# A change to a kernel

A Trainium2 kernel in raw Bass. Each change is traced through the code before it is run; then its result is given, and at the end why.

## The inputs

From the reference program:

~~~python
kernel_name = 'mk_seq_postln_d1_jaxref_r4_feef26'
_drawn_inputs = setup_inputs
def setup_inputs(seed: int=0):
    np.random.seed(seed)
    _w = jnp.asarray
    def _L0_attn_setup():
        import jax, jax.numpy as jnp
        import numpy as np
        B, N, C = (8, 1024, 256)
        key = jax.random.key(seed)
        k1, k2, k3 = jax.random.split(key, 3)
        x = jax.random.normal(k1, (B, N, C), dtype=jnp.float32)
        w_qkv = jax.random.normal(k2, (3 * C, C), dtype=jnp.float32) * C ** (-0.5)
        w_conv1 = jax.random.normal(k3, (C,), dtype=jnp.float32) * C ** (-0.5)
        return {'x': x, 'w_qkv': w_qkv, 'w_conv1': w_conv1}
    _L0_attn_in = _L0_attn_setup()
    def _L0_ffn_setup():
        import jax, jax.numpy as jnp
        import numpy as np
        D = 256
        H = 192
        E = 8
        K = 2
        NS = 2
        ROUTE_SCALE = 1.0
        def _gated_mlp(x, w1, w2):
            h = x @ w1.T
            y, g = jnp.split(h, 2, axis=-1)
            return y * jax.nn.silu(g) @ w2.T
        key = jax.random.key(seed)
        ks = jax.random.split(key, 6)
        s = 0.02
        return {'x': jax.random.normal(ks[0], (2, 256, D), jnp.float32), 'gate_w': jax.random.normal(ks[1], (E, D), jnp.float32) * s, 'W1': jax.random.normal(ks[2], (E, 2 * H, D), jnp.float32) * s, 'W2': jax.random.normal(ks[3], (E, D, H), jnp.float32) * s, 'Ws1': jax.random.normal(ks[4], (2 * NS * H, D), jnp.float32) * s, 'Ws2': jax.random.normal(ks[5], (D, NS * H), jnp.float32) * s}
    _L0_ffn_in = _L0_ffn_setup()
    _d = {'L0_attn_x': _L0_attn_in['x'], 'L0_attn_w_qkv': _L0_attn_in['w_qkv'], 'L0_attn_w_conv1': _L0_attn_in['w_conv1'], 'L0_ffn_gate_w': _L0_ffn_in['gate_w'], 'L0_ffn_W1': _L0_ffn_in['W1'], 'L0_ffn_W2': _L0_ffn_in['W2'], 'L0_ffn_Ws1': _L0_ffn_in['Ws1'], 'L0_ffn_Ws2': _L0_ffn_in['Ws2']}
    _x0 = _d['L0_attn_x']
    _d['L0_attn_x'] = jax.random.normal(jax.random.fold_in(jax.random.key(seed), 1), (2, 2048, 256), dtype=_x0.dtype)
    del _x0
    return _d
def setup_inputs(seed=0):
    import zlib
    import numpy as np
    out = dict(_drawn_inputs(seed))
    spreads = {}
    factors = {'L0_ffn_gate_w': 8.0,
     'L0_ffn_W1': 8.0,
     'L0_ffn_W2': 8.0,
     'L0_ffn_Ws1': 2.875,
     'L0_ffn_Ws2': 2.794}
    for name, (base, spread) in spreads.items():
        noise = np.random.default_rng([zlib.crc32(name.encode()), seed]).standard_normal(out[name].shape)
        drawn = base * np.exp(spread * noise) if base else spread * noise
        out[name] = jnp.asarray(drawn.astype(out[name].dtype))
    for name, factor in factors.items():
        out[name] = (out[name] * factor).astype(out[name].dtype)
    return out
~~~

## The kernel

This version passes the check below. Parts that the changes do not touch are left out, as marked.

~~~python
from contextlib import ExitStack
import numpy as np
import concourse.bass as bass
import concourse.mybir as mybir
F32 = mybir.dt.float32
F32R = mybir.dt.float32r
I32 = mybir.dt.int32
ALU = mybir.AluOpType
ACT = mybir.ActivationFunctionType
AX = mybir.AxisListType
RMAX = bass.bass_isa.ReduceOp.max
RADD = bass.bass_isa.ReduceOp.add
P = 128
B, N, C = 2, 2048, 256
TB = N // P
NT = B * TB
KC = C // P
E, K, H = 8, 2, 192
F = 2 * H
HS = 384
MC = HS // P
G = 4
GT = G * P
NG = NT // G
NP = NG // 2
EPS = 1e-5
SCALE = float(C) ** -0.5
CAP = B * N + P
BLOCKS = (K * B * N + E * (P - 1)) // P
NBK = -(-BLOCKS // 4) * 4
# ... lines 31 to 40 stand in the diff
        def sem(name):
            return ctx.enter_context(nc.semaphore(name))
        def pair(name):
            return [sem(f"{name}_even"), sem(f"{name}_odd")]
        xs = sb("xs", [P, NT, C])
        w1hi, w1lo = (sb(f"w1{n}", [P, E, KC, F], F32R) for n in ("hi", "lo"))
        w2hi, w2lo = (sb(f"w2{n}", [P, E, C], F32R) for n in ("hi", "lo"))
# ... lines 48 to 54 stand in the diff
        stage = sb("stage", [P, 2, 3072])
        bxhi, bxlo = ([sb(f"bx{n}{i}", [P, KC, P], F32R) for i in range(2)] for n in ("hi", "lo"))
        bhhi = [sb(f"bhhi{i}", [P, 2, P], F32R) for i in range(2)]
        bhlo = [sb(f"bhlo{i}", [P, P], F32R) for i in range(2)]
# ... lines 59 to 65 left out
        agent = sb("agent", [P, B, TB])
        tok = sb("tok", [P, B, TB])
        tok2 = sb("tok2", [P, B, TB])
        lv = sb("lv", [P, B, TB])
        att = sb("att", [P, C])
        small = sb("small", [P, B, 8])
        bst = sb("bst", [P, G, 6])
        mv = sb("mv", [P, NT, 2])
        rstd = sb("rstd", [P, NT])
        rn = sb("rn", [P, 3, TB])
        fmv = sb("fmv", [P, G, 2])
# ... lines 77 to 100 stand in the diff
        wq = mix[:, 0, :].rearrange("p (k c) -> p k c", k=KC)
        wv = mix[:, 1, :].rearrange("p (k c) -> p k c", k=KC)
# ... lines 103 to 117 stand in the diff
        agentf = agent[:].rearrange("p b t -> p (b t)")
        lvf = lv[:].rearrange("p b t -> p (b t)")
        bank_x, bank_y, bank_h, bank_t = banks[0:2], banks[2:4], banks[4:6], banks[6:8]
        s_x = [sem(f"x_loaded{n}") for n in range(2 * B)]
        s_wq, s_wkv, s_gate = sem("wq_loaded"), sem("wkv_loaded"), sem("gate_loaded")
        s_raw = [sem(f"raw_loaded{n}") for n in range(5)]
        s_whi, s_wlo, s_gset = sem("weights_hi"), sem("weights_lo"), sem("gate_split")
        s_mem, s_set = sem("cleared"), sem("constants")
        s_pad = sem("padding_written")
        s_dve, s_pe, s_act, s_pool = sem("att_vector"), sem("att_tensor"), sem("att_scalar"), sem("att_pool")
        s_ag, s_lv, s_add, s_stat, s_agg = sem("agent"), sem("token_logits"), sem("att_added"), sem("ln1_sums"), sem("ln1_stats")
        s_x2, s_xtp, s_xhi, s_xt = sem("x2"), sem("x2t_psum"), sem("x2t_hi"), sem("x2t")
        s_lg, s_sh, s_ex, s_m = sem("logits"), sem("logits_shifted"), sem("exps"), sem("chosen")
        s_pos, s_slot, s_sc = sem("positions"), sem("slots"), pair("scattered")
        (s_lsum, s_lmax, s_esum, s_rcp, s_score, s_top8, s_idx, s_sel, s_place, s_tmp) = (
            sem(f"route_{n}") for n in ("logits", "max", "sum", "reciprocal", "scores", "top8", "index", "masks",
                                        "places", "terms"))
        s_h = [sem(f"hidden_psum{m}") for m in range(MC)]
        s_sg = [sem(f"silu{m}") for m in range(MC)]
        s_pr = [sem(f"product{m}") for m in range(MC)]
        s_hhi = [sem(f"hidden_hi{m}") for m in range(MC)]
        s_ht = sem("hidden")
        s_z = [sem(f"shared_psum{u}") for u in range(2)]
        s_zev = [sem(f"shared_added{u}") for u in range(2)]
# ... lines 142 to 153 stand in the diff
        s_fin, s_out, s_tick = sem("ln2_ready"), pair("out_stored"), sem("wait_taken")
        block = ctx.enter_context(nc.Block())
        NEWTON = ("std_rcp", "square", "times_var", "newton", "rstd")
        DVE = ["tok_shift0", "tok_shift1", "g0", "max0", "tok_rcp0", "tok_rcp1", "tok0", "tok1", "sum_rcp0", "att0", "g1",
               "col0", "lmax0", "lneg0", "psum_rcp0", "max1", "sum_rcp1", "att1", "col1", "lmax1", "lneg1", "psum_rcp1",
               "s0", *(n + "0" for n in NEWTON), "s1", *(n + "1" for n in NEWTON)]
        PE = ["g0", "logits0", "g1", "col0", "r0", "logits1", "col1", "r1", "s0", "value0", "s1", "value1"]
        SCALAR = ["tok_exp0", "tok_exp1", "exp0", "p0", "exp1", "p1", "std0", "value1", "std1"]
# ... lines 162 to 170 left out
        def sl(start, size=1):
            return slice(start, start + size) if isinstance(start, int) else bass.ds(start, size)
        def groups(eng, body):
# ... lines 174 to 178 left out
            for n in (NG - 1, NG):
                body(n, (n - 1) % 2)
        def later(n, by=1):
            return not isinstance(n, int) or n > by
        def more(n):
            return not isinstance(n, int) or n < NG
        def nth(n, of, k):
            return (n - 1) * of + k + 1
        def blocks(eng, step, each_four=None):
            def static(j):
                def at(d):
                    b = j + d
                    return (b // 2 + 1, b % 2, b // 4 + 1, b % 4) if 0 <= b < NBK else None
                return at
            for j in range(-AHEAD, 8):
                step(static(j))
            with eng.Fori(2, NBK // 4 - 1) as i:
# ... lines 196 to 198 left out
                def count(times, off):
# ... lines 200 to 208 left out
        def pad_regions(eng, experts):
            eng.wait_ge(s_mem, 2)
            eng.wait_ge(s_ends, 1)
            for e in experts:
                r = eng.value_load(zrow[0:1, e:e + 1], min_val=0, max_val=ROWS - P)
                eng.dma_start(rows_in[bass.ds(r, P), :], clear[:]).then_inc(s_pad, 16)
# ... lines 215 to 228 left out
        def _(sp):
            sp.dma_start(wq, w_qkv[0:C].rearrange("(k p) c -> p k c", p=P)).then_inc(s_wq, 16)
            sp.dma_start(wcol[:], w_conv).then_inc(s_wq, 16)
            for n in range(2 * B):
                half = slice(n % 2 * TB // 2, (n % 2 + 1) * TB // 2)
                sp.dma_start(xs[:, n * TB // 2:(n + 1) * TB // 2, :],
                             x[n // 2].rearrange("(p j) c -> p j c", j=TB)[:, half, :]).then_inc(s_x[n], 16)
            sp.dma_start(wkvt, w_kv_t.rearrange("(k p) c -> p k c", p=P)).then_inc(s_wkv, 16)
            sp.dma_start(wv, w_qkv[2 * C:3 * C].rearrange("(k p) c -> p k c", p=P)).then_inc(s_wkv, 16)
            sp.dma_start(gatef[:], gate_t.rearrange("(k p) e -> p k e", p=P)).then_inc(s_gate, 16)
            sp.dma_start(RAW[0][:, 0:S1].rearrange("p (k f) -> p k f", k=KC),
                         ws1_t.rearrange("(k p) f -> p k f", p=P)).then_inc(s_raw[0], 16)
            sp.dma_start(RAW[0][:, S1:].rearrange("p (m c) -> p m c", m=MC),
                         ws2_t.rearrange("(m p) c -> p m c", p=P)).then_inc(s_raw[0], 16)
            for n in range(2):
                if n == 1:
                    sp.wait_ge(s_whi, SPLIT[0])
                    sp.wait_ge(s_wlo, SPLIT[0])
                for e in range(4):
                    sp.dma_start(RAW[1 + n].rearrange("p (e k f) -> p e k f", e=4, k=KC)[:, e],
                                 w1_t[4 * n + e].rearrange("(k p) f -> p k f", p=P)).then_inc(s_raw[1 + n], 16)
            sp.wait_ge(s_whi, SPLIT[1])
            sp.wait_ge(s_wlo, SPLIT[1])
            sp.dma_start(RAW[3].rearrange("p (e c) -> p e c", e=E),
                         w2_t[:, 0:P].rearrange("e p c -> p e c")).then_inc(s_raw[3], 16)
            sp.wait_ge(s_whi, SPLIT[2])
            sp.wait_ge(s_wlo, SPLIT[2])
            for n in range(2):
                sp.dma_start(RAW[4][n * HR:(n + 1) * HR].rearrange("p (e c) -> p e c", e=E),
                             w2_t[:, P:H].rearrange("e p c -> p e c")).then_inc(s_raw[4], 16)
            sp.wait_ge(s_mem, 2)
            for n in range(IDLE):
                sp.dma_start(rows_in[E * CAP + n * P:E * CAP + (n + 1) * P, :], clear[:]).then_inc(s_pad, 16)
            pad_regions(sp, range(0, E // 2))
            for n in range(2):
                sp.wait_ge(s_sc[n], 16 * K * G * NP)
            sp.wait_ge(s_pad, 16 * (IDLE + E))
            sp.wait_ge(s_tbl, 1)
            sp.wait_ge(s_whi, SPLIT[4])
            sp.wait_ge(s_wlo, SPLIT[4])
# ... lines 269 to 292 stand in the diff
        def _(pool):
            pool.memset(ones[:], 1.0).then_inc(s_mem, 1)
            pool.memset(ident[:], 0.0)
# ... lines 296 to 302 stand in the diff
            pool.affine_select(out=tri[:], in_=tri[:], compare_op=ALU.is_gt, fill=0.0, base=0,
                               pattern=[[1, P]], channel_multiplier=-1)
# ... lines 305 to 310 stand in the diff
                for m, (dst, src) in enumerate(LO[n]):
                    pool.wait_ge(s_whi, SPLIT[n])
                    pool.tensor_tensor(dst, src, HI[n][m][0].bitcast(F32), ALU.subtract).then_inc(s_wlo, 1)
            for n in range(3):
                low(n)
            for b in range(B):
# ... lines 317 to 321 left out
            for q in range(NG):
                pool.wait_ge(s_slot, q + 1)
                for t in range(G):
                    for k in range(K):
# ... lines 326 to 342 stand in the diff
                act.wait_ge(s_raw[n], 16 * dmas)
                for dst, src in HI[n]:
                    act.activation(dst, src, ACT.Copy).then_inc(s_whi, 1)
            def channel_exp(b):
# ... lines 347 to 349 left out
                act.activation(att[:], banks[2][:, b * C:(b + 1) * C], ACT.Exp, bias=small[:, b, 0:1],
# ... lines 351 to 355 left out
            def std(b):
                act.wait_ge(s_agg, NP * (b + 1))
                act.activation(rn[:, 0, :], mv[:, b * TB:(b + 1) * TB, 1], ACT.Sqrt, bias=epst[:]).then_inc(s_act, 1)
            high(0, 2)
            for b in range(B):
# ... lines 361 to 371 left out
            def rows_hi(n):
                if later(n):
# ... lines 374 to 377 left out
            def group(n, par):
# ... lines 379 to 381 left out
                for m in range(MC):
                    buf = (par + m) % 2
                    act.wait_ge(s_h[m], n)
                    act.activation(sg[buf], banks[5 + 2 * buf][:], ACT.Silu).then_inc(s_sg[m], 1)
                    if m == 0 and later(n):
                        act.wait_ge(s_z[1], n - 1)
                    act.wait_ge(s_pr[m], n)
                    act.activation(hthi[:, m, :], prod[buf], ACT.Copy).then_inc(s_hhi[m], 1)
                if more(n):
                    rows_hi(n + 1)
                    if isinstance(n, int) and n == 2:
# ... lines 393 to 397 left out
            act.activation(att[:], banks[3][:, C:2 * C], ACT.Copy).then_inc(s_act, 1)
# ... lines 399 to 401 left out
            def step(at):
                if rows := at(1):
                    c, par, _, _ = rows
                    act.wait_ge(s_bxp[par], c)
                    act.activation(bxhi[par][:].rearrange("p k t -> p (k t)"), bank_x[par][:, 0:C],
                                   ACT.Copy).then_inc(s_bxhi[par], 1)
                if now := at(0):
                    c, par, _, _ = now
                    act.wait_ge(s_bh[par], c)
                    act.activation(bsg[par], bank_h[par][:, H:F], ACT.Silu).then_inc(s_bsg[par], 1)
                if hidden := at(-1):
                    c, par, _, _ = hidden
                    act.wait_ge(s_bhp[par], c)
                    act.activation(bhhi[par][:].rearrange("p k t -> p (k t)"), bank_t[par][:, 0:2 * P],
                                   ACT.Copy).then_inc(s_bhhi[par], 1)
                if result := at(-2):
# ... lines 418 to 424 stand in the diff
            with act.Fori(1, NG + 1) as n:
                act.wait_ge(s_var, n)
                act.activation(frn[:, 0, :], fmv[:, :, 1], ACT.Sqrt, bias=epst[:]).then_inc(s_std, 1)
        @block.tensor
        def _(pe):
            pe.wait_ge(s_wq, 32)
            pe.wait_ge(s_dve, 1)
            for k in range(KC):
                mm = pe.matmul(banks[0][:, 0:C], wide[:, 0, k * P:(k + 1) * P], wq[:, k, :],
                               start=(k == 0), stop=(k == KC - 1))
            mm.then_inc(s_pe, 1)
            def weighted_sum(bank, b, weight):
                for k in range(KC):
                    for t in range(TB):
                        mm = pe.matmul(bank[:, 8 * b + k:8 * b + k + 1], xs[:, b * TB + t, k * P:(k + 1) * P],
                                       weight[:, b, t:t + 1], start=(t == 0), stop=(t == TB - 1))
                return mm
            def with_matrix(row, spread, matrix):
                for k in range(KC):
                    mm = pe.matmul(row, spread[:, k * P:(k + 1) * P], matrix(k), start=(k == 0), stop=(k == KC - 1))
                return mm
            def channel_sums(b):
                pe.wait_ge(s_ag, TB * (b + 1))
                weighted_sum(banks[1], b, agent).then_inc(s_pe, 1)
            def channel_logits(b):
                pe.wait_ge(s_dve, dve(b, "g"))
                pe.wait_ge(s_wkv, 32)
                with_matrix(banks[2][:, b * C:(b + 1) * C], wide[:, 1 + b], lambda k: wkvt[:, k, 0:C]).then_inc(s_pe, 1)
            def column_and_r(b):
# ... lines 454 to 459 left out
                with_matrix(banks[4][:, b * C:(b + 1) * C], wide[:, 1 + b], lambda k: wv[:, k, :]).then_inc(s_pe, 1)
# ... lines 461 to 463 left out
            def value(b, row, spread):
                pe.wait_ge(s_dve, dve(b, "s"))
                with_matrix(row, spread, lambda k: wkvt[:, k, C:2 * C]).then_inc(s_pe, 1)
# ... lines 467 to 484 left out
            def places(n):
# ... lines 486 to 491 left out
                pe.matmul(banks[2][:, 64:64 + G * E].rearrange("p (t e) -> p t e", t=G), ones[:],
                          seen[:].unsqueeze(1).broadcast_to([P, G, E]), start=False, stop=True).then_inc(s_pos, 1)
            def group(n, par):
# ... lines 495 to 504 left out
                for m in range(MC):
                    buf = (par + m) % 2
                    if m == 2:
                        pe.wait_ge(s_pr[0], n)
                    elif later(n):
                        pe.wait_ge(s_pr[m + 1], n - 1)
                        if m == 0:
                            pe.wait_ge(s_zev[0], n - 1)
# ... lines 513 to 522 left out
                else:
                    pe.wait_ge(s_slot, NG)
                    pe.matmul(banks[2][:, 128:128 + E], ones[:], seen[:], start=True, stop=True).then_inc(s_cnt, 1)
                pe.wait_ge(s_pr[1], n)
                for u, bank in enumerate((banks[4 + 2 * (1 - par)], banks[3])):
                    if u == 1 and later(n):
                        pe.wait_ge(s_zev[1], n - 1)
# ... lines 530 to 542 left out
            pe.wait_ge(s_tbl, 1)
            pe.wait_ge(s_zev[1], NG)
# ... lines 545 to 555 left out
            def step(at):
                if rows := at(1):
                    c, par, quad, buf = rows
                    pe.wait_ge(s_ld[buf], 16 * quad)
# ... lines 560 to 562 left out
                if now := at(0):
                    c, par, _, buf = now
# ... lines 565 to 577 left out
                if result := at(-2):
                    c, par, _, buf = result
                    e = expert(c, par, (buf + 2) % 4)
                    pe.wait_ge(s_bht[par], c)
                    if not (isinstance(c, int) and c == 1):
                        pe.wait_ge(s_byev[par], c - 1)
# ... lines 584 to 588 left out
                    mm.then_inc(s_by[par], 1)
            blocks(pe, step, load_experts)
        @block.vector
        def _(vec):
            def spread(dst, col, scale):
                for k in range(KC):
                    ins = vec.tensor_scalar(dst[:, k * P:(k + 1) * P], ones[:], col[:, k:k + 1], scale, ALU.mult, ALU.mult)
                return ins
            vec.wait_ge(s_wq, 32)
            vec.wait_ge(s_mem, 1)
            spread(wide[:, 0, :], wcol, 1.0).then_inc(s_dve, 1)
            def dots(row, dst, b, done):
                for t in range(b * TB, (b + 1) * TB):
                    if t % (TB // 2) == 0:
                        vec.wait_ge(s_x[t // (TB // 2)], 16)
# ... lines 604 to 607 left out
            def tok_shift(b):
                vec.wait_ge(s_ag, TB * (b + 1))
                vec.tensor_tensor(tok2[:, b, :], agent[:, b, :], agent[:, b, :], ALU.subtract).then_inc(s_dve, 1)
            def spread_sums(b):
                vec.wait_ge(s_pe, pe_at(b, "g"))
                spread(wide[:, 1 + b, :], banks[1][:, 8 * b:8 * b + KC], SCALE).then_inc(s_dve, 1)
# ... lines 614 to 617 left out
            def channel_softmax(b):
# ... lines 619 to 621 left out
                vec.tensor_scalar(att[0:1, :], att[0:1, :], small[0:1, b, 7:8], None, ALU.mult).then_inc(s_dve, 1)
            def spread_column(b):
                vec.wait_ge(s_pe, pe_at(b, "col"))
                spread(wide[:, 1 + b, :], banks[3][:, 8 * b:8 * b + KC], 1.0).then_inc(s_dve, 1)
            def token_logits(b):
                vec.wait_ge(s_pe, pe_at(b, "r"))
                dots(banks[4][:, b * C:(b + 1) * C], lvf, b, s_lv)
                vec.wait_ge(s_lv, TB * (b + 1))
                vec.tensor_reduce(small[:, b, 2:3], lv[:, b, :], AX.X, ALU.max).then_inc(s_dve, 1)
                vec.wait_ge(s_pool, pool_at(b, "max"))
                vec.tensor_scalar(small[:, b, 4:5], small[:, b, 3:4], -1.0, None, ALU.mult).then_inc(s_dve, 1)
# ... lines 633 to 638 left out
            def add_attention(g, row):
                for t in range(g * G, (g + 1) * G):
                    ins = vec.scalar_tensor_tensor(xs[:, t, :], row, tokf[:, t:t + 1], xs[:, t, :], ALU.mult, ALU.add)
                ins.then_inc(s_add, 1)
                vec.wait_ge(s_add, g + 1)
                for t in range(G):
                    ins = vec.bn_stats(bst[:, t, :], xs[:, g * G + t, :])
                ins.then_inc(s_stat, 1)
                vec.wait_ge(s_stat, g + 1)
                for t in range(G):
                    ins = vec.bn_aggr(mv[:, g * G + t, :], bst[:, t, :])
                ins.then_inc(s_agg, 1)
            def inverse_std(b):
                var = mv[:, b * TB:(b + 1) * TB, 1]
# ... lines 653 to 655 left out
                vec.tensor_tensor(rn[:, 2, :], rn[:, 1, :], rn[:, 1, :], ALU.mult).then_inc(s_dve, 1)
                vec.wait_ge(s_dve, dve(b, "square"))
                vec.scalar_tensor_tensor(rn[:, 2, :], var, EPS, rn[:, 2, :], ALU.add, ALU.mult).then_inc(s_dve, 1)
                vec.wait_ge(s_dve, dve(b, "times_var"))
                vec.tensor_scalar(rn[:, 2, :], rn[:, 2, :], -0.5, 1.5, ALU.mult, ALU.add).then_inc(s_dve, 1)
                vec.wait_ge(s_dve, dve(b, "newton"))
                vec.tensor_tensor(rstd[:, b * TB:(b + 1) * TB], rn[:, 1, :], rn[:, 2, :], ALU.mult).then_inc(s_dve, 1)
                vec.wait_ge(s_dve, dve(b, "rstd"))
            vec.wait_ge(s_pe, 1)
            for b in range(B):
                dots(banks[0][:, 0:C], agentf, b, s_ag)
# ... lines 667 to 670 left out
            vec.tensor_tensor(gate[:, :, 1, :], gatef[:], gate[:, :, 0, :].bitcast(F32), ALU.subtract).then_inc(s_gset, 1)
            spread_sums(0)
            channel_max(0)
            for b in range(B):
                vec.wait_ge(s_act, act_at(b, "tok_exp"))
                vec.reciprocal(tok2[:, b, :], tok[:, b, :]).then_inc(s_dve, 1)
            for b in range(B):
                vec.wait_ge(s_dve, dve(b, "tok_rcp"))
                vec.tensor_tensor(tok[:, b, :], tok[:, b, :], tok2[:, b, :], ALU.mult).then_inc(s_dve, 1)
# ... lines 680 to 687 left out
            spread_value(0, wide[:, 1])
            vec.wait_ge(s_pe, pe_at(0, "value"))
            for g in range(NP):
                add_attention(g, banks[6][:, 0:C])
            inverse_std(0)
            vec.wait_ge(s_set, 1)
            def normalise(n, par):
                tile = (n - 1) * G if isinstance(n, int) else vec.snap((n - 1) * G)
# ... lines 696 to 702 stand in the diff
                for k in range(KC):
# ... lines 704 to 710 stand in the diff
                vec.wait_ge(s_lsum, n)
                vec.tensor_reduce(r4[:, 0], rt[:, 0], AX.X, ALU.max).then_inc(s_lmax, 1)
                vec.wait_ge(s_lmax, n)
                vec.tensor_tensor(rt[:, 1], rt[:, 0], r4[:, 0].unsqueeze(2).broadcast_to([P, G, E]),
                                  ALU.subtract).then_inc(s_sh, 1)
                vec.wait_ge(s_ex, n)
                vec.tensor_reduce(r4[:, 1], rt[:, 2], AX.X, ALU.add).then_inc(s_esum, 1)
                vec.wait_ge(s_esum, n)
                vec.reciprocal(r4[:, 2], r4[:, 1]).then_inc(s_rcp, 1)
                vec.wait_ge(s_rcp, n)
                vec.tensor_tensor(rt[:, 3], rt[:, 2], r4[:, 2].unsqueeze(2).broadcast_to([P, G, E]),
                                  ALU.mult).then_inc(s_score, 1)
                vec.wait_ge(s_score, n)
                vec.sem_inc(s_tick, 1)
                for t in range(G):
                    ins = vec.max(m8[:, t, :], rt[:, 3, t, :])
                ins.then_inc(s_top8, 1)
                vec.wait_ge(s_top8, n)
                vec.sem_inc(s_tick, 1)
                for t in range(G):
                    ins = vec.max_index(i8[:, t, :], m8[:, t, :], rt[:, 3, t, :])
                ins.then_inc(s_idx, 1)
                vec.tensor_copy(top[:, sl(tile, G), :], m8[:, :, 0:K])
                vec.wait_ge(s_idx, n)
                for k in range(K):
# ... lines 736 to 742 stand in the diff
                vec.wait_ge(s_pos, n)
                vec.tensor_tensor(rt[:, 8], banks[2][:, 64:64 + G * E].rearrange("p (t e) -> p t e", t=G),
                                  ebase[:].unsqueeze(1).broadcast_to([P, G, E]), ALU.add).then_inc(s_place, 1)
                vec.tensor_reduce(rt[:, 4, 0, :], rt[:, 7].rearrange("p t e -> p e t"), AX.X, ALU.add)
                vec.wait_ge(s_place, n)
                for k in range(K):
                    ins = vec.tensor_tensor(rt[:, 5 + k], rt[:, 5 + k], rt[:, 8], ALU.mult)
                ins.then_inc(s_tmp, 1)
                vec.wait_ge(s_tmp, n)
                vec.tensor_tensor(seen[:], seen[:], rt[:, 4, 0, :], ALU.add)
                for k in range(K):
                    with nc.allow_low_precision(reason="row numbers below 2**24: exact"):
                        ins = vec.tensor_reduce(slot[:, sl(tile, G), k:k + 1], rt[:, 5 + k], AX.X, ALU.add)
                ins.then_inc(s_slot, 1)
            steps = [0]
            def table(ins):
# ... lines 759 to 772 stand in the diff
                vec.memset(unit, 1.0)
                table(vec.tensor_copy(count, banks[2][:, 128:128 + E]))
                vec.tensor_tensor(zrow[:], count[0:1, :], ebase[0:1, :], ALU.add).then_inc(s_ends, 1)
                table(vec.tensor_tensor(over, thr[:].unsqueeze(1).broadcast_to([P, E, NT]),
# ... lines 777 to 794 stand in the diff
                    table(vec.scalar_tensor_tensor(pack[:], pack[:], float(E), near[k], ALU.mult, ALU.add))
# ... lines 796 to 802 stand in the diff
                        slots(n, tile)
                    vec.wait_ge(s_sg[m], n)
                    vec.tensor_tensor(prod[buf], banks[4 + 2 * buf][:], sg[buf], ALU.mult).then_inc(s_pr[m], 1)
                    vec.wait_ge(s_hhi[m], n)
                    vec.tensor_tensor(htlo[:, m, :], prod[buf], hthi[:, m, :].bitcast(F32), ALU.subtract).then_inc(s_ht, 1)
                    if m == 0 and more(n):
                        if isinstance(n, int) and n == 1:
# ... lines 810 to 814 left out
                    block_table()
                for u, bank in enumerate((banks[4 + 2 * (1 - par)], banks[3])):
                    if isinstance(n, int) and n <= 2:
                        vec.wait_ge(s_act, act_at(1, "value"))
# ... lines 819 to 838 stand in the diff
                    vec.wait_ge(s_bxhi[par], c)
                    vec.tensor_tensor(bxlo[par][:].rearrange("p k t -> p (k t)"), bank_x[par][:, 0:C],
                                      bxhi[par][:].rearrange("p k t -> p (k t)").bitcast(F32),
                                      ALU.subtract).then_inc(s_bx[par], 1)
                if now := at(0):
                    c, par, _, _ = now
                    vec.wait_ge(s_bsg[par], c)
                    vec.tensor_tensor(bprod[par][:, 0:H], bank_h[par][:, 0:H], bsg[par], ALU.mult)
                    vec.tensor_tensor(bprod[par][:, H:2 * P], bank_h[par][:, P:H], bsg[par][:, P:H],
                                      ALU.mult).then_inc(s_bpr[par], 1)
                if hidden := at(-1):
                    c, par, _, _ = hidden
                    vec.wait_ge(s_bhhi[par], c)
                    vec.tensor_tensor(bhlo[par][:], bank_t[par][:, 0:P], bhhi[par][:, 0, :].bitcast(F32), ALU.subtract)
                    vec.tensor_tensor(bhhi[par][HR:P, 1, :], bank_t[par][HR:P, P:2 * P],
                                      bhhi[par][HR:P, 1, :].bitcast(F32), ALU.subtract).then_inc(s_bht[par], 1)
# ... lines 855 to 869 stand in the diff
                for t in range(G):
                    ins = vec.bn_stats(bst[:, t, :], z[:, t, :])
                ins.then_inc(s_bst, 1)
                vec.wait_ge(s_bst, n)
                vec.sem_inc(s_tick, 1)
                for t in range(G):
                    ins = vec.bn_aggr(fmv[:, t, :], bst[:, t, :])
                ins.then_inc(s_var, 1)
# ... lines 878 to 880 left out
                vec.tensor_tensor(frn[:, 2, :], frn[:, 1, :], frn[:, 1, :], ALU.mult).then_inc(s_n[1], 1)
                vec.wait_ge(s_n[1], n)
                vec.scalar_tensor_tensor(frn[:, 2, :], fmv[:, :, 1], EPS, frn[:, 2, :], ALU.add, ALU.mult).then_inc(s_n[2], 1)
                vec.wait_ge(s_n[2], n)
                vec.tensor_scalar(frn[:, 2, :], frn[:, 2, :], -0.5, 1.5, ALU.mult, ALU.add).then_inc(s_n[3], 1)
                vec.wait_ge(s_n[3], n)
                vec.tensor_tensor(frn[:, 3, :], frn[:, 1, :], frn[:, 2, :], ALU.mult).then_inc(s_n[4], 1)
                vec.wait_ge(s_n[4], n)
                for t in range(G):
                    ins = vec.tensor_scalar(z[:, t, :], z[:, t, :], fmv[:, t, 0:1], frn[:, 3, t:t + 1], ALU.subtract,
                                            ALU.mult)
                ins.then_inc(s_fin, 1)
            groups(vec, final)
def kernel(**inputs):
# ... lines 895 to 899 left out
    arrays = {
        "x": laid("L0_attn_x"),
        "w_qkv": laid("L0_attn_w_qkv"),
        "w_kv_t": np.ascontiguousarray(np.transpose(inputs["L0_attn_w_qkv"])[:, C:]),
# ... lines 904 to 910 left out
    args = [nc.dram_tensor(n, a.shape, mybir.dt.from_np(a.dtype), kind="ExternalInput").ap() for n, a in arrays.items()]
    out = nc.dram_tensor("out", (B, N, C), F32, kind="ExternalOutput").ap()
# ... lines 913 to 915 left out
~~~

## The check

Each version is built for the chip and then run in the instruction-level simulator with its race detector on. The run must end, and the outputs must be finite and agree with the reference within bounds. A version can fail by a data race, a semaphore race, a deadlock, NaN or inf, wrong values, a read of memory that it has not written, or a refusal by the build. The simulator fills memory that was never written with NaN and refuses most reads of bytes that still belong to an earlier tile.

## Change 1, to the kernel above

~~~diff
--- before.py
+++ after.py
@@ -31,10 +31,12 @@
 AHEAD = 3
 IDLE = 8
 ROWS = E * CAP + IDLE * P
+CX = C + 2
+DUMMY = K * B * N
 HR = H - P
 def post_norm_layer(nc, x, w_qkv, w_kv_t, w_conv, gate_t, w1_t, w2_t, ws1_t, ws2_t, out):
-    rows_in = nc.dram_tensor("rows_in", [ROWS, C], F32, kind="Internal").ap()
-    rows_out = nc.dram_tensor("rows_out", [NBK * P, C], F32, kind="Internal").ap()
+    rows_in = nc.dram_tensor("rows_in", [ROWS, CX], F32, kind="Internal").ap()
+    rows_out = nc.dram_tensor("rows_out", [DUMMY + K * P, C], F32, kind="Internal").ap()
     with ExitStack() as ctx:
         def sb(name, shape, dt=F32):
             return ctx.enter_context(nc.sbuf_tensor(name, shape, dt))
@@ -48,7 +50,7 @@
         w2rhi, w2rlo = (sb(f"w2r{n}", [P, E, C], F32R) for n in ("hi", "lo"))
         ws1hi, ws1lo = (sb(f"ws1{n}", [P, KC, 2 * HS], F32R) for n in ("hi", "lo"))
         ws2hi, ws2lo = (sb(f"ws2{n}", [P, MC, C], F32R) for n in ("hi", "lo"))
-        x2 = [sb(f"x2_{n}", [P, G, C]) for n in range(2)]
+        x2 = [sb(f"x2_{n}", [P, G, CX]) for n in range(2)]
         xthi, xtlo = (sb(f"xt{n}", [P, KC, GT], F32R) for n in ("hi", "lo"))
         hthi, htlo = (sb(f"ht{n}", [P, MC, GT], F32R) for n in ("hi", "lo"))
         mix = sb("mix", [P, 4, GT])
@@ -77,24 +79,24 @@
         frn = sb("frn", [P, 4, G])
         top = sb("top", [P, NT, K])
         slot = sb("slot", [P, NT, K], I32)
-        eid = sb("eid", [P, NT, K])
-        place = sb("place", [P, NT, K], I32)
+        twice = sb("twice", [P, NT])
+        place = sb("place", [P, NBK], I32)
         rt = sb("rt", [P, 9, G, E])
         r4 = sb("r4", [P, 3, G])
         seen = sb("seen", [P, E])
         ebase = sb("ebase", [P, E])
-        jota = sb("jota", [1, NBK])
+        jota = sb("jota", [P, NBK])
         thr = sb("thr", [P, NT])
-        te = sb("te", [1, 2, NBK])
+        te = sb("te", [P, 2, NBK])
         tc = sb("tc", [P, 6, E])
-        clear = sb("clear", [P, C])
+        clear = sb("clear", [P, CX])
         m8 = sb("m8", [P, G, 8])
         i8 = sb("i8", [P, G, 8], mybir.dt.uint32)
         eota = sb("eota", [P, E])
         zrow = sb("zrow", [1, E], I32)
         brow = sb("brow", [1, NBK], I32)
         bexp = sb("bexp", [1, NBK], I32)
-        bexpf = sb("bexpf", [1, NBK])
+        bexpf = sb("bexpf", [P, NBK])
         pack = sb("pack", [1, NBK // 4 - 1])
         packed = sb("packed", [1, NBK // 4 - 1], I32)
         banks = [ctx.enter_context(nc.psum_tensor(f"bank{n}", [P, 512], F32)) for n in range(8)]
@@ -103,15 +105,15 @@
         wkvt = mix[:, 2:4, :]
         sg = [mix[:, n, :] for n in range(2)]
         prod = [mix[:, 2 + n, :] for n in range(2)]
-        wide = x2[0]
-        junk = x2[1]
+        wide = x2[0][:, :, 0:C]
+        junk = x2[1][:, :, 0:C]
         flat = stage[:, 0, :]
-        xg = [flat[:, n * C:(n + 1) * C] for n in range(4)]
-        bsg = [flat[:, 1024 + n * H:1024 + (n + 1) * H] for n in range(2)]
-        bprod = [flat[:, 1408 + n * 2 * P:1408 + (n + 1) * 2 * P] for n in range(2)]
-        by = [flat[:, 1920 + n * C:1920 + (n + 1) * C] for n in range(4)]
-        got = [[stage[:, k, n * G * C:(n + 1) * G * C].rearrange("p (t c) -> p t c", t=G) for n in range(2)]
-               for k in range(K)]
+        xg = [flat[:, n * CX:(n + 1) * CX] for n in range(4)]
+        bsg = [flat[:, 1040 + n * H:1040 + (n + 1) * H] for n in range(2)]
+        bprod = [flat[:, 1424 + n * 2 * P:1424 + (n + 1) * 2 * P] for n in range(2)]
+        by = [flat[:, 1936 + n * C:1936 + (n + 1) * C] for n in range(4)]
+        got = [stage[:, n, 0:G * K * C].rearrange("p (t k c) -> p t k c", t=G, k=K) for n in range(2)]
+        summed = [mix[:, 2 * n:2 * n + 2, :].rearrange("p a (t c) -> p (a t) c", c=C) for n in range(2)]
         mvf = mv[:].rearrange("p t s -> p (t s)")
         topf = top[:].rearrange("p t k -> p (t k)")
         tokf = tok[:].rearrange("p b t -> p (b t)")
@@ -142,12 +144,13 @@
         s_cnt, s_tb, s_tbl, s_pack = (sem("counts"), sem("table_steps"), sem("block_table"),
                                        sem("experts_packed"))
         s_ends = sem("ends_of_regions")
-        s_place_out = sem("result_places")
+        s_to = sem("block_places")
         s_ld = [sem(f"rows_loaded{n}") for n in range(4)]
         s_bxp, s_bxhi, s_bx = pair("rows_t_psum"), pair("rows_t_hi"), pair("rows_t")
         s_bh, s_bsg, s_bpr = pair("expert_hidden"), pair("expert_silu"), pair("expert_product")
         s_bhp, s_bhhi, s_bht = pair("expert_ht_psum"), pair("expert_ht_hi"), pair("expert_ht")
-        s_by, s_byev, s_st = pair("expert_out"), pair("expert_row"), pair("rows_stored")
+        s_by, s_byev = pair("expert_out"), pair("expert_row")
+        s_st = [sem(f"rows_stored{n}") for n in range(4)]
         s_got, s_first, s_sum = pair("gathered"), sem("first_added"), sem("summed")
         s_bst, s_var, s_std = sem("ln2_sums"), sem("ln2_stats"), sem("ln2_std")
         s_n = [sem(f"ln2_newton{n}") for n in range(5)]
@@ -269,24 +272,27 @@
             def step(at):
                 if load := at(AHEAD):
                     c, par, quad, buf = load
+                    if not (isinstance(quad, int) and quad == 1):
+                        sp.wait_ge(s_to, (quad - 2) * 4 + buf + 1)
                     if not (isinstance(c, int) and c <= 2):
                         sp.wait_ge(s_bxp[par], c - 2)
                     r = sp.value_load(brow[0:1, block_id(c, par)], min_val=0, max_val=ROWS - P)
                     sp.dma_start(xg[buf], rows_in[bass.ds(r, P), :]).then_inc(s_ld[buf], 16)
-                store = at(-2)
-                if store and store[1] == 1:
-                    c, par, quad, buf = store
-                    for n in range(2):
-                        sp.wait_ge(s_byev[n], c)
-                    sp.dma_start(rows_out[sl((c - 1) * 2 * P, 2 * P), :].rearrange("(n p) c -> p n c", n=2),
-                                 flat[:, 1920 + (buf - 1) * C:1920 + (buf + 1) * C].rearrange("p (n c) -> p n c", n=2)
-                                 ).then_inc(s_st[buf // 2], 16)
             blocks(sp, step)
-            for q in range(NG):
-                sp.wait_ge(s_fin, q + 1)
-                n = q * G
-                sp.dma_start(out[n // TB].rearrange("(p j) c -> p j c", j=TB)[:, n % TB:n % TB + G, :],
-                             got[0][q % 2]).then_inc(s_out[q % 2], 16)
+            for n in range(4):
+                sp.wait_ge(s_st[n], 16 * (NBK // 4))
+            tokens = rows_out[0:DUMMY].rearrange("(b p j k) c -> b p j k c", b=B, p=P, k=K)
+            for q in range(NG + 2):
+                if q < NG:
+                    if q >= 2:
+                        sp.wait_ge(s_sum, q - 1)
+                    n = q * G
+                    sp.dma_start(got[q % 2], tokens[n // TB][:, n % TB:n % TB + G]).then_inc(s_got[q % 2], 16)
+                if q >= 2:
+                    sp.wait_ge(s_fin, q - 1)
+                    n = (q - 2) * G
+                    sp.dma_start(out[n // TB].rearrange("(p j) c -> p j c", j=TB)[:, n % TB:n % TB + G, :],
+                                 summed[q % 2]).then_inc(s_out[q % 2], 16)
             for par in range(2):
                 sp.wait_ge(s_out[par], 16 * NP)
         @block.gpsimd
@@ -296,7 +302,9 @@
             pool.memset(epst[:], EPS)
             pool.memset(seen[:], 0.0)
             pool.memset(tri[:], 1.0)
-            pool.memset(clear[:], 0.0).then_inc(s_mem, 1)
+            pool.memset(clear[:, 0:C], 0.0)
+            pool.iota(clear[:, C:CX], [[0, 2]], base=DUMMY, channel_multiplier=K,
+                      allow_small_or_imprecise_dtypes=True).then_inc(s_mem, 1)
             pool.wait_ge(s_mem, 2)
             pool.affine_select(out=ident[:], in_=ident[:], compare_op=ALU.not_equal, fill=1.0, base=0,
                                pattern=[[-1, P]], channel_multiplier=1)
@@ -305,6 +313,8 @@
             pool.iota(ebase[:], [[CAP, E]], base=0, channel_multiplier=0, allow_small_or_imprecise_dtypes=True)
             pool.iota(eota[:], [[1, E]], base=0, channel_multiplier=0, allow_small_or_imprecise_dtypes=True)
             pool.iota(jota[:], [[1, NBK]], base=0, channel_multiplier=0, allow_small_or_imprecise_dtypes=True)
+            pool.iota(twice[:], [[K * N, B], [K, TB]], base=0, channel_multiplier=K * TB,
+                      allow_small_or_imprecise_dtypes=True)
             pool.iota(thr[:], [[P, NT]], base=0, channel_multiplier=0,
                       allow_small_or_imprecise_dtypes=True).then_inc(s_set, 1)
             def low(n):
@@ -326,17 +336,16 @@
                         pool.indirect_dma_start(
                             rows_in[0:E * CAP, :], bass.IndirectOffsetOnAxis(slot[:, q * G + t, k:k + 1], 0),
                             x2[q % 2][:, t, :], None).then_inc(s_sc[q % 2], 16)
-            for n in range(2):
-                pool.wait_ge(s_st[n], 16 * (NBK // 4))
-            pool.wait_ge(s_place_out, 1)
-            for q in range(NG):
-                if q >= 2:
-                    pool.wait_ge(s_out[q % 2], 16 * (q // 2))
-                for t in range(G):
-                    for k in range(K):
-                        pool.indirect_dma_start(
-                            got[k][q % 2][:, t, :], None, rows_out[:, :],
-                            bass.IndirectOffsetOnAxis(place[:, q * G + t, k:k + 1], 0)).then_inc(s_got[q % 2], 16)
+            pool.wait_ge(s_tbl, 1)
+            for j in range(NBK):
+                buf = j % 4
+                pool.wait_ge(s_ld[buf], 16 * (j // 4 + 1))
+                pool.tensor_scalar(place[:, j:j + 1], xg[buf][:, C + 1:CX], bexpf[:, j:j + 1], xg[buf][:, C:C + 1],
+                                   ALU.is_equal, ALU.add).then_inc(s_to, 1)
+                pool.wait_ge(s_to, j + 1)
+                pool.wait_ge(s_byev[j % 2], j // 2 + 1)
+                pool.indirect_dma_start(rows_out[:, :], bass.IndirectOffsetOnAxis(place[:, j:j + 1], 0), by[buf],
+                                        None).then_inc(s_st[buf], 16)
         @block.scalar
         def _(act):
             def high(n, dmas):
@@ -418,7 +427,7 @@
                     c, par, quad, buf = result
                     act.wait_ge(s_by[par], c)
                     if not (isinstance(quad, int) and quad == 1):
-                        act.wait_ge(s_st[buf // 2], 16 * (quad - 1))
+                        act.wait_ge(s_st[buf], 16 * (quad - 1))
                     act.activation(by[buf], bank_y[par][:, 0:C], ACT.Copy).then_inc(s_byev[par], 1)
             blocks(act, step)
             act.preload_act_table(ACT.Sqrt)
@@ -696,7 +705,7 @@
                 if later(n, 2):
                     vec.wait_ge(s_sc[par], (n - 1 - par) * (16 * K * G // 2))
                 for t in range(G):
-                    ins = vec.tensor_scalar(x2[par][:, t:t + 1, :], xs[:, sl(tile + t), :], mvf[:, sl(2 * (tile + t))],
+                    ins = vec.tensor_scalar(x2[par][:, t:t + 1, 0:C], xs[:, sl(tile + t), :], mvf[:, sl(2 * (tile + t))],
                                             rstd[:, sl(tile + t)], ALU.subtract, ALU.mult)
                 ins.then_inc(s_x2, 1)
             def rows_lo(n):
@@ -704,7 +713,7 @@
                     vec.wait_ge(s_xhi, nth(n, KC, k))
                     ins = vec.tensor_tensor(xtlo[:, k, :], banks[k][:], xthi[:, k, :].bitcast(F32), ALU.subtract)
                 ins.then_inc(s_xt, 1)
-            def route(n, tile):
+            def route(n, tile, par):
                 vec.wait_ge(s_lg, n)
                 vec.tensor_reduce(rt[:, 0], banks[2][:, 0:2 * G * E].rearrange("p (t h e) -> p t e h", t=G, h=2), AX.X,
                                   ALU.add).then_inc(s_lsum, 1)
@@ -736,7 +745,8 @@
                     ins = vec.tensor_tensor(rt[:, 5 + k], eota[:].unsqueeze(1).broadcast_to([P, G, E]),
                                             i8[:, :, k:k + 1].broadcast_to([P, G, E]), ALU.is_equal)
                 ins.then_inc(s_sel, 1)
-                vec.tensor_copy(eid[:, sl(tile, G), :], i8[:, :, 0:K])
+                vec.tensor_copy(x2[par][:, :, C + 1:CX], i8[:, :, 1:2])
+                vec.tensor_copy(x2[par][:, :, C:C + 1], twice[:, sl(tile, G)].unsqueeze(2))
                 vec.wait_ge(s_sel, n)
                 vec.tensor_tensor(rt[:, 7], rt[:, 5], rt[:, 6], ALU.add).then_inc(s_m, 1)
             def slots(n, tile):
@@ -759,14 +769,11 @@
                 steps[0] += 1
                 ins.then_inc(s_tb, 1)
                 vec.wait_ge(s_tb, steps[0])
-            count, nblk, last, unit, shift = (tc[:, n, :] for n in range(5))
+            count, nblk, last, unit = (tc[:, n, :] for n in range(4))
             bid, start = te[:, 0, :], te[:, 1, :]
             space = stage[:, 1, :]
-            grid = [space[0:1, n * NBK * E:(n + 1) * NBK * E].rearrange("p (j e) -> p j e", e=E) for n in range(2)]
+            grid = [space[:, n * NBK * E:(n + 1) * NBK * E].rearrange("p (j e) -> p j e", e=E) for n in range(2)]
             over = space[:, 2 * NBK * E:2 * NBK * E + E * NT].rearrange("p (e t) -> p e t", e=E)
-            own = [space[:, 1408 + n * NT * K * E:1408 + (n + 1) * NT * K * E].rearrange("p (s e) -> p s e", e=E)
-                   for n in range(2)]
-            flat_k = [a[:].rearrange("p t k -> p (t k)") for a in (eid, slot, place)]
             def block_table():
                 vec.wait_ge(s_cnt, 1)
                 vec.wait_ge(s_wlo, SPLIT[4])
@@ -777,18 +784,18 @@
                                         count.unsqueeze(2).broadcast_to([P, E, NT]), ALU.is_lt))
                 table(vec.tensor_reduce(nblk, over, AX.X, ALU.add))
                 table(vec.tensor_tensor_scan(last, unit, nblk, 0.0, ALU.mult, ALU.add))
-                table(vec.tensor_tensor(grid[0], jota[:].unsqueeze(2).broadcast_to([1, NBK, E]),
-                                        last[0:1, :].unsqueeze(1).broadcast_to([1, NBK, E]), ALU.is_ge))
-                table(vec.tensor_tensor(grid[1], grid[0], nblk[0:1, :].unsqueeze(1).broadcast_to([1, NBK, E]), ALU.mult))
+                table(vec.tensor_tensor(grid[0], jota[:].unsqueeze(2).broadcast_to([P, NBK, E]),
+                                        last.unsqueeze(1).broadcast_to([P, NBK, E]), ALU.is_ge))
+                table(vec.tensor_tensor(grid[1], grid[0], nblk.unsqueeze(1).broadcast_to([P, NBK, E]), ALU.mult))
                 vec.tensor_reduce(bid, grid[0], AX.X, ALU.add)
                 table(vec.tensor_reduce(start, grid[1], AX.X, ALU.add))
                 vec.tensor_scalar(bexpf[:], bid, float(E - 1), None, ALU.min)
-                vec.tensor_scalar(bexp[:], bid, float(E - 1), None, ALU.min)
+                vec.tensor_scalar(bexp[:], bid[0:1], float(E - 1), None, ALU.min)
                 table(vec.tensor_tensor(start, jota[:], start, ALU.subtract))
                 table(vec.tensor_scalar(bid, bid, float(CAP), None, ALU.mult))
-                table(vec.scalar_tensor_tensor(brow[:], start, float(P), bid, ALU.mult, ALU.add))
+                table(vec.scalar_tensor_tensor(brow[:], start[0:1], float(P), bid[0:1], ALU.mult, ALU.add))
                 vec.engine_nop().then_inc(s_tbl, 1)
-                near = [bexpf[:, o:o + NBK - 4].rearrange("o (q f) -> o q f", f=4)[:, :, f]
+                near = [bexpf[0:1, o:o + NBK - 4].rearrange("o (q f) -> o q f", f=4)[:, :, f]
                         for o, f in ((0, 2), (0, 3), (4, 0), (4, 1), (4, 2), (4, 3))]
                 table(vec.tensor_copy(pack[:], near[5]))
                 for k in (4, 3, 2, 1):
@@ -796,7 +803,7 @@
                 vec.scalar_tensor_tensor(packed[:], pack[:], float(E), near[0], ALU.mult, ALU.add).then_inc(s_pack, 1)
             def group(n, par):
                 tile = (n - 1) * G if isinstance(n, int) else vec.snap((n - 1) * G)
-                route(n, tile)
+                route(n, tile, par)
                 for m in range(MC):
                     buf = (par + m) % 2
                     if m == 2:
@@ -819,20 +826,13 @@
                         add_attention(NP + 2 * (n - 1) + u, att[:])
                     vec.wait_ge(s_z[u], n)
                     vec.tensor_tensor(xs[:, sl(tile + 2 * u, 2), :], bank[:].rearrange("p (t c) -> p t c", t=2),
-                                      x2[par][:, 2 * u:2 * u + 2, :], ALU.add).then_inc(s_zev[u], 1)
+                                      x2[par][:, 2 * u:2 * u + 2, 0:C], ALU.add).then_inc(s_zev[u], 1)
                 if isinstance(n, int) and n == 2:
                     inverse_std(1)
             normalise(1, 0)
             spread_value(1, junk[:, G - 1])
             rows_lo(1)
             groups(vec, group)
-            table(vec.tensor_tensor(shift, last, nblk, ALU.subtract))
-            table(vec.scalar_tensor_tensor(shift, shift, float(P), ebase[:], ALU.mult, ALU.subtract))
-            table(vec.tensor_tensor(own[0], eota[:].unsqueeze(1).broadcast_to([P, NT * K, E]),
-                                    flat_k[0].unsqueeze(2).broadcast_to([P, NT * K, E]), ALU.is_equal))
-            table(vec.tensor_tensor(own[1], own[0], shift.unsqueeze(1).broadcast_to([P, NT * K, E]), ALU.mult))
-            table(vec.tensor_reduce(flat_k[0], own[1], AX.X, ALU.add))
-            vec.tensor_tensor(flat_k[2], flat_k[1], flat_k[0], ALU.add).then_inc(s_place_out, 1)
             def step(at):
                 if rows := at(1):
                     c, par, _, _ = rows
@@ -855,15 +855,17 @@
             blocks(vec, step)
             def final(n, par):
                 tile = (n - 1) * G if isinstance(n, int) else vec.snap((n - 1) * G)
-                vec.wait_ge(s_got[par], (n + 1 - par) * (16 * K * G // 2))
-                z = got[0][par]
-                for t in range(G):
-                    ins = vec.scalar_tensor_tensor(z[:, t:t + 1, :], z[:, t:t + 1, :], topf[:, sl((tile + t) * K)],
+                if later(n, 2):
+                    vec.wait_ge(s_out[par], (n - 1 - par) * (16 // 2))
+                vec.wait_ge(s_got[par], (n + 1 - par) * (16 // 2))
+                z = summed[par]
+                for t in range(G):
+                    ins = vec.scalar_tensor_tensor(z[:, t:t + 1, :], got[par][:, t:t + 1, 0, :], topf[:, sl((tile + t) * K)],
                                                    xs[:, sl(tile + t), :], ALU.mult, ALU.add)
                 ins.then_inc(s_first, 1)
                 vec.wait_ge(s_first, n)
                 for t in range(G):
-                    ins = vec.scalar_tensor_tensor(z[:, t:t + 1, :], got[1][par][:, t:t + 1, :],
+                    ins = vec.scalar_tensor_tensor(z[:, t:t + 1, :], got[par][:, t:t + 1, 1, :],
                                                    topf[:, sl((tile + t) * K + 1)], z[:, t:t + 1, :], ALU.mult, ALU.add)
                 ins.then_inc(s_sum, 1)
                 vec.wait_ge(s_sum, n)
~~~

### Trace

1. Hunks, in order.
 - Constants: `CX` = 258, `DUMMY` = 8192. `rows_in` becomes [ROWS, 258] and `rows_out` [8448, 256].
 - `x2` and `clear` widen to 258. `twice` replaces `eid`. `place` becomes [P, 72]. `jota`, `te` and `bexpf` span all partitions.
 - Views: `xg`, `bsg`, `bprod` and `by` are re-offset. `got` is one half of `stage` per parity. `summed` aliases `mix`. `wide` and `junk` take columns 0:C.
 - Semaphores: `s_to` replaces `s_place_out`, and `s_st` becomes four.
 - SP: loads wait on `s_to`. The block store is removed. Plain gathers and delayed output stores are added.
 - Pool: tag iotas are added. The 64 gathers become 72 scatters into `rows_out`.
 - ACT waits on `s_st[buf]`. Vector writes tags into `x2`, builds the table on all partitions, drops the place arithmetic, and sums into `summed`.

2. Space. `eid` frees 256 B. `twice` adds 128, `place` 32, `x2` 64 and `clear` 8, so the net is -24 B. In `flat`, `xg` ends at 1032 (limit 1040), `bsg` at 1424, `bprod` at 1936 and `by` at 2960 of 3072. In `space`, the two grids take 1152 and `over` ends at 1408.

3. Are the tags right? `twice` is b·4096 + 2t + 32p = 2(2048b + 16p + t), which matches `(b p j k)` with j = 16. Column C+1 is the second expert. The place is `is_equal` against `bexpf[:, j]`, plus column C, giving 2·token + k. A token's two experts differ, so both rows get written. Values stay below 2^24.

4. Are tags written in time? `twice` precedes `s_set`, which Vector waits on before `normalise`. Both tag copies come before `s_m`, `s_pos` and `s_slot` on Vector, and Pool scatters after `s_slot`. For reuse, `normalise(3)` waits for `s_sc[0]` at 128, one group's eight DMAs, before the new tags for that half.

5. Place operand. `pool.tensor_scalar` reads SBUF only, with two F32 [P,1] scalars and an int32 output. Pool waits `s_ld[buf]` and `s_tbl`, and `bexpf` is written before the `s_tbl` nop. The DMA waits `s_to >= j + 1` before using the column, which closes the cross-core read as well.

6. Does reloading `xg` overwrite an unread tag? For block 4 (quad 2, buf 0) the wait is `s_to >= 1`, and for block 71 (quad 18, buf 3) it is 68, i.e. block 67. Those are exactly the previous users. The PE reader is still covered by `s_bxp[par] >= c - 2`.

7. Can the new wait cycle? Loading j needs `s_to` of j-4. Pool reaches that after `s_byev` of j-5, and PE and ACT produce it in step j-3, where the newest rows needed are j-2. Load j-2 is issued earlier, so there is progress. ACT's `s_st[buf]` wait for block j needs the scatter of j-4, which depends on nothing later.

8. Removed SP store: its `s_byev` waits moved to Pool, `pool.wait_ge(s_byev[j % 2], j // 2 + 1)`. Block 0 needs 1 and block 71 needs 36. ACT overwrites `by[buf]` only after `s_st[buf]` reaches 16·(quad-1). With one semaphore per buffer, no other DMA can fill that count.

9. Tail. SP waits each `s_st` at 16·18 before reading `rows_out`, so every block's scratch use is finished before `got` overwrites it. q = 2 waits `s_sum >= 1`. `final(1)` needs `s_got[0]` 16, and `final(3)` needs 32 and `s_out[0]` 16. SP stores q-2 after issuing load q, so there is no cycle. `summed` covers old `sg`/`prod`; Vector has waited `s_sg` and `s_hhi`, and for its own `htlo` read of `prod` `s_z`, which PE raises after waiting `s_ht`, so their last users are done.

10. Where do padding rows go? `pool.iota(clear[:, C:CX], [[0, 2]], base=DUMMY, channel_multiplier=K` puts 8192 + 2p in both columns of row p. The expert comparison is then false and the place is 8192 + 2p, at most 8446, in bounds. Within one block the padding rows are distinct p.

11. Across blocks? `pad_regions` copies all of `clear` at each expert's end, so the first padding row of every expert carries tag 8192. Idle blocks read `rows_in[E * CAP + n * P...]`, with tags 8192 to 8446. `BLOCKS` is (8192 + 1016)//128 = 71 and `NBK` is 72, so at least block 71 is idle. If 71 blocks are in use, block 70 belongs to the last non-empty expert and, unless its count is a multiple of 128, writes row 8192 too. With fewer in use, two or more adjacent idle blocks write all 128 dummy rows each.

12. Does anything order scatters j and j+1? Pool between them waits `s_ld`, `s_to` and `s_byev`; none follows scatter j's completion. `s_st[buf]` reaches Pool only through ACT's `by` reuse, so it orders j with j+4. Blocks 70 and 71 use `s_st[2]` and `s_st[3]`. Both run on the Pool queue, but the Trainium skill, on DMA, says two DMAs through the same engine or queue are not ordered in their writes and that the completion semaphore is the ordering available. So the writes to row 8192 are unordered.

13. Do the old scatters share this? The `rows_in` scatters use distinct slots, and pads start past each count, so their actual bytes are disjoint. The old `rows_out` stores were disjoint too. The overlapping writes are new. No one reads the dummy rows (`rows_out[0:DUMMY]`), so values survive.

14. Weighing. Arithmetic, waits and bounds hold; the one fault found is write against write on the dummy rows of `rows_out`, present whenever two nearby blocks hold padding, which the idle tail makes practically certain. Whether a run reports it depends on the scatter's actual rows being compared and the shared queue not counting as order. The forecast is a data race, with a pass the main alternative.

Verdict before the run: it fails with a data race (chance of passing: 42 in 100).

### Result

The version failed with a data race.

~~~text
RaceCondition: Single-core race (core 0)
WRITE(rows_out) without proper synchronization with prior op WRITE(rows_out) that updates rows_stored3 to 272, but this WRITE only waited on rows_stored3 >= 256. Both are SDMA packets (numbered per (queue, engine) ring, over the whole run, in the order their producers registered them): prior is packet #131 on SWDGE queue 0 (qPoolDynamic) engine 4; current is packet #132 on SWDGE queue 0 (qPoolDynamic) engine 0: different SDMA engines of one queue, and nothing but a waited semaphore orders packets across engines. Remedy: wait the earlier DMA's semaphore before issuing the later one, or keep eve [cut]
Prior Instruction I-1207 :  PL DMACopy out=[dt.float32@rows_out_set:[[256, 8448], [1, 256]]] in=[dt.float32@stage_set+2704:[[6144, 128], [1, 256]], dt.int32@place_set+67:[[72, 128], [1, 1]], R[Pool_last_index_1205]] queue=qPoolDynamic mode=Copy oob_is_err=True cce_op=AluOpType.bypass single_packet=False ant_dge_precooked=False  update:S[rows_stored3]+=16
Current Instruction I-1214 :  PL DMACopy out=[dt.float32@rows_out_set:[[256, 8448], [1, 256]]] in=[dt.float32@stage_set+1936:[[6144, 128], [1, 256]], dt.int32@place_set+68:[[72, 128], [1, 1]], R[Pool_last_index_1212]] queue=qPoolDynamic mode=Copy oob_is_err=True cce_op=AluOpType.bypass single_packet=False ant_dge_precooked=False  update:S[rows_stored0]+=16
~~~

## Trying a fix

Step 12 found it: `place_set+67` and `+68` are scatters 67 and 68. Scatter 67 brings `rows_stored3` to 272, while the path to scatter 68 waited only for 256, block 63's count. Packets #131 and #132 ran on different engines. The message's remedy text is cut.

~~~diff
--- before.py
+++ after.py
@@ -345,4 +345,6 @@
                 pool.wait_ge(s_to, j + 1)
                 pool.wait_ge(s_byev[j % 2], j // 2 + 1)
+                if j > 0:
+                    pool.wait_ge(s_st[(j - 1) % 4], 16 * ((j - 1) // 4 + 1))
                 pool.indirect_dma_start(rows_out[:, :], bass.IndirectOffsetOnAxis(place[:, j:j + 1], 0), by[buf],
                                         None).then_inc(s_st[buf], 16)
~~~

Scatter 68 now waits for `s_st[3]` at 16 * 17 = 272, and by the same rule every scatter follows the full completion of its predecessor. That increment needs nothing later, so no cycle appears. The next increment on the waited semaphore comes from scatter j + 3, issued after the wait. No space or totals change. The remaining risk is a fault in the untested tail of gathers and stores; a pass is likely. Chance of passing: 87 in 100.

The patched version passed the check.

The pass confirms that waiting for the previous scatter's completion closes the race and that no fault remained behind it in the checked run; the patched version was not run on a chip. The patch cures the fault but adds more order than needed: real rows are disjoint, yet each scatter after the first now waits for the one before. It gives up the overlap of up to four scatters. The tags are another place to mend: if the padding of blocks whose scatters can be in flight together named different dummy rows, the scatters would need no order among themselves.

## Why change 1 failed

The deciding rule stands in the message and in what the Trainium skill says on DMA: nothing but a waited semaphore orders writes across SDMA engines, so one Pool queue is not enough. Before the change the SP stores took a separate 256-row range for each pair of blocks, so they needed no order among themselves.

A chip's output would not suffer from this overlap: `tokens` reads only `rows_out[0:DUMMY]`, so only the checker objects. No chip run was made.

The trace in hindsight. The forecast was right. Steps 11 and 12 decided it: repeated dummy rows, and no wait on the previous scatter's completion. Recounted: `BLOCKS` 71, `NBK` 72, -24 B, `s_to` 68 for block 71, `s_st` 288 at the tail. The pair used as the example in step 12, blocks 70 and 71, was one instance; the run reported an earlier pair and bears out the claim that `s_st[buf]` orders only j with j+4. The result settles step 14's doubt: a shared Pool queue does not count as order across SDMA engines. Step 4's reuse argument needs the call order of `normalise` and `route`, partly in left-out lines. The patched version leaves the access patterns of steps 6 to 9 as they were, and it passed.

To carry over. When contiguous stores become indirect scatters whose padding lands in a dump area, check that dump rows differ across all scatters in flight, not just within one. Otherwise find something that orders the two, such as a wait on the earlier scatter's completion semaphore, before a scatter that writes the same rows is issued.
